# A change to a kernel

A Trainium2 kernel in Tile. Each change is traced through the code before it is run; then its result is given, and at the end why.

## The kernel

This version passes the check below.

~~~python
from contextlib import ExitStack
import concourse.bass as bass
import concourse.tile as tile
from concourse import mybir
from concourse.masks import make_identity
from concourse._compat import with_exitstack
F32 = mybir.dt.float32
U8 = mybir.dt.uint8
I32 = mybir.dt.int32
AF = mybir.ActivationFunctionType
ALU = mybir.AluOpType
AX = mybir.AxisListType
P = 128
LN_EPS = 1e-5
L2_EPS = 1e-12
SCALE = 8.0
MASKED = 1e30
BIG = 3e38
@with_exitstack
def kernel_body(ctx: ExitStack, tc: tile.TileContext, a: dict, out: bass.AP):
    nc = tc.nc
    x, lat = a["x"], a["ctx_1024"]
    B, S, D = x.shape
    M = lat.shape[1]
    wq, wkv, wo = a["L0_xattn_Wq"], a["L0_xattn_Wkv"], a["L0_xattn_Wo"]
    INNER = wq.shape[1]
    DH = 64
    H = INNER // DH
    NC = D // P
    NI = INNER // P
    NT = S // P
    NK = NT + 1
    KEYS = S + M
    E = a["L0_ffn_router_w"].shape[1]
    RH = a["L0_ffn_routed_w1"].shape[2]
    NS, _, SH = a["L0_ffn_shared_w1"].shape
    NRC = RH // P
    NTT = B * NT
    TB = 512
    NTB = B * S // TB
    TPB = TB // P
    NL = 2 * NTT + E - 1
    const = ctx.enter_context(tc.tile_pool(name="const", bufs=1))
    keep = ctx.enter_context(tc.tile_pool(name="keep", bufs=1))
    at = ExitStack()
    ac = at.enter_context(tc.tile_pool(name="ac", bufs=1))
    xs = []
    cs = []
    for b in range(B):
        xt = keep.tile([P, NT, D], F32, name=f"x{b}")
        for g in range(NT // 4):
            nc.sync.dma_start(
                out=xt[:, 4 * g : 4 * g + 4, :],
                in_=x[b, 4 * g * P : (4 * g + 4) * P, :].rearrange("(t p) d -> p t d", p=P),
            )
        xs.append(xt)
        ct = ac.tile([M, D], F32, name=f"c{b}")
        nc.scalar.dma_start(out=ct, in_=lat[b])
        cs.append(ct)
    wkv_sb = ac.tile([P, NC, 2 * INNER], F32, name="wkv_sb")
    nc.scalar.dma_start(out=wkv_sb, in_=wkv.rearrange("(c p) f -> p c f", p=P))
    wq_sb = ac.tile([P, NC, INNER], F32, name="wq_sb")
    nc.scalar.dma_start(out=wq_sb, in_=wq.rearrange("(c p) f -> p c f", p=P))
    wo_sb = ac.tile([P, NI, D], F32, name="wo_sb")
    nc.scalar.dma_start(out=wo_sb, in_=wo.rearrange("(c p) f -> p c f", p=P))
    rw_sb = const.tile([P, NC, E], F32, name="rw_sb")
    nc.scalar.dma_start(out=rw_sb, in_=a["L0_ffn_router_w"].rearrange("(c p) f -> p c f", p=P))
    def column(name):
        t = ac.tile([P, NC], F32, name=f"col_{name}")
        with nc.allow_non_contiguous_dma(reason="a short vector, one element per partition"):
            nc.gpsimd.dma_start(out=t, in_=a[name].rearrange("(c p) -> p c", p=P))
        return t
    def head_column(name):
        t = ac.tile([P, 1], F32, name=f"col_{name}")
        for r in range(P // DH):
            nc.gpsimd.dma_start(
                out=t[r * DH : (r + 1) * DH, :], in_=a[name].rearrange("(d o) -> d o", o=1)
            )
        return t
    def row(pool, name, n):
        t = pool.tile([P, n], F32, name=f"row_{name}")
        nc.gpsimd.dma_start(out=t, in_=a[name].partition_broadcast(P))
        return t
    lxw, lxb = column("L0_xattn_ln_x_w"), column("L0_xattn_ln_x_b")
    llw, llb = column("L0_xattn_ln_l_w"), column("L0_xattn_ln_l_b")
    qs, ks = head_column("L0_xattn_q_scale"), head_column("L0_xattn_k_scale")
    low, lob = row(ac, "L0_xattn_ln_o_w", D), row(ac, "L0_xattn_ln_o_b", D)
    ebias = row(const, "L0_ffn_expert_bias", E)
    ident = const.tile([P, P], F32, name="ident")
    make_identity(nc, ident)
    neghalf = const.tile([P, NT], F32, name="neghalf")
    nc.gpsimd.memset(neghalf, -0.5)
    revidx_i = const.tile([P, E], I32, name="revidx_i")
    nc.gpsimd.iota(revidx_i, pattern=[[-1, E]], base=E, channel_multiplier=0)
    revidx = const.tile([P, E], F32, name="revidx")
    nc.vector.tensor_copy(revidx, revidx_i)
    ones = const.tile([P, P], F32, name="ones")
    nc.gpsimd.memset(ones, 1.0)
    tri = const.tile([P, P], F32, name="tri")
    nc.gpsimd.affine_select(
        out=tri, in_=ones, pattern=[[1, P]], compare_op=ALU.is_gt, fill=0.0, base=0, channel_multiplier=-1
    )
    tileno_i = const.tile([P, NL], I32, name="tileno_i")
    nc.gpsimd.iota(tileno_i, pattern=[[1, NL]], base=0, channel_multiplier=0)
    tileno = const.tile([P, NL], F32, name="tileno")
    nc.vector.tensor_copy(tileno, tileno_i)
    upto = const.tile([P, NL], F32, name="upto")
    nc.vector.tensor_scalar(out=upto, in0=tileno, scalar1=float(P), scalar2=None, op0=ALU.mult)
    mbias = []
    for b in range(B):
        m32 = ac.tile([P, M // 4], I32, name=f"m32_{b}")
        nc.gpsimd.dma_start(out=m32, in_=a["mask"][b].partition_broadcast(P))
        mb = ac.tile([P, M + KEYS], F32, name=f"mbias{b}")
        nc.gpsimd.memset(mb[:, M:KEYS], 0.0)
        for o in (0, KEYS):
            nc.vector.tensor_scalar(
                out=mb[:, o : o + M], in0=m32.bitcast(U8), scalar1=1.0, scalar2=MASKED,
                op0=ALU.subtract, op1=ALU.mult,
            )
        mbias.append(mb)
    dram = ctx.enter_context(tc.tile_pool(name="dram", bufs=1, space=bass.MemoryType.DRAM))
    sorted_x = dram.tile([(NL + 1) * P, D], F32, name="sorted_x")
    sorted_y = dram.tile([NL * P, D], F32, name="sorted_y")
    for i in range(0, (NL + 1) * P, 4 * P):
        nc.sync.dma_start(
            out=sorted_x[i : i + 4 * P, :].rearrange("(p r) d -> p (r d)", p=P), in_=mbias[0][:, M:KEYS]
        )
    h2T = [keep.tile([P, NC, TB], F32, name=f"h2T{i}") for i in range(NTB)]
    h2 = dram.tile([NTT * P, D], F32, name="h2")
    def power(pool, o, v, tag, op, const_):
        n = o.shape[1]
        t = pool.tile([P, NT], F32, tag=tag, name=tag)[: o.shape[0], :n]
        nc.vector.tensor_scalar(out=t, in0=v, scalar1=const_, scalar2=None, op0=op)
        nc.gpsimd.tensor_tensor(out=o, in0=t, in1=neghalf[: o.shape[0], :n], op=ALU.pow)
    with at:
        kvp = at.enter_context(tc.tile_pool(name="kvp", bufs=1))
        big = at.enter_context(tc.tile_pool(name="big", bufs=4))
        prob = at.enter_context(tc.tile_pool(name="prob", bufs=4))
        wk = at.enter_context(tc.tile_pool(name="wk", bufs=2))
        sm = at.enter_context(tc.tile_pool(name="sm", bufs=4))
        ps_tp = at.enter_context(tc.tile_pool(name="ps_tp", bufs=2, space=bass.MemoryType.PSUM))
        ps_po = at.enter_context(tc.tile_pool(name="ps_po", bufs=1, space=bass.MemoryType.PSUM))
        NB = 5
        SCW = NB * TB
        MID = 2 * TB
        def stats(v, mv):
            st = sm.tile([P, nc.vector.BN_STATS_DIM], F32, tag="st", name="st")[: v.shape[0], :]
            nc.vector.bn_stats(out=st, in_=v)
            nc.vector.bn_aggr(out=mv, in_=st)
        kc = kvp.tile([P, NI, 2, M], F32, name="kc")
        nc.gpsimd.memset(kc, 0.0)
        def transposes_of(n):
            return ps_tp.tile([P, 4, P], F32, tag="tp", name=n)
        def normalized(b):
            xt, ct = xs[b], cs[b]
            xhT = big.tile([P, NC, KEYS], F32, tag="big", name="xhT")
            mv = sm.tile([P, NT, 2], F32, name="mv", bufs=2)
            for t in range(NT):
                stats(xt[:, t, :], mv[:, t, :])
            r1 = sm.tile([P, NT], F32, name="r1", bufs=2)
            power(sm, r1, mv[:, :, 1], "ve", ALU.add, LN_EPS)
            v2 = sm.tile([P, NT], F32, name="v2", bufs=2)
            nc.vector.tensor_tensor(out=v2, in0=mv[:, :, 1], in1=r1, op=ALU.mult)
            nc.vector.tensor_tensor(out=v2, in0=v2, in1=r1, op=ALU.mult)
            r2 = sm.tile([P, NT], F32, name="r2", bufs=2)
            power(sm, r2, v2, "ve", ALU.add, LN_EPS)
            nc.vector.tensor_tensor(out=r2, in0=r2, in1=r1, op=ALU.mult)
            for g in range(NT // 4):
                pst = [transposes_of(f"pst{c}") for c in range(NC)]
                for i in range(4):
                    t = 4 * g + i
                    xn = wk.tile([P, D], F32, tag="hn", name="xn", bufs=3)
                    nc.vector.tensor_scalar(
                        out=xn, in0=xt[:, t, :], scalar1=mv[:, t, 0:1], scalar2=r2[:, t : t + 1],
                        op0=ALU.subtract, op1=ALU.mult,
                    )
                    for c in range(NC):
                        nc.tensor.transpose(pst[c][:, i, :], xn[:, c * P : (c + 1) * P], ident)
                for c in range(NC):
                    nc.scalar.activation(
                        xhT[:, c, g * 4 * P : (g + 1) * 4 * P], pst[c].rearrange("p t k -> p (t k)"),
                        AF.Identity, bias=llb[:, c : c + 1], scale=llw[:, c : c + 1],
                    )
            mvc = sm.tile([P, 2], F32, name="mvc")[:M, :]
            stats(ct, mvc)
            rc = sm.tile([P, 1], F32, name="rc")[:M, :]
            power(sm, rc, mvc[:, 1:2], "ve", ALU.add, LN_EPS)
            cn = wk.tile([P, D], F32, tag="hn", name="cn", bufs=3)[:M, :]
            nc.vector.tensor_scalar(
                out=cn, in0=ct, scalar1=mvc[:, 0:1], scalar2=rc, op0=ALU.subtract, op1=ALU.mult
            )
            psc = transposes_of("psc")[:, :NC, :M]
            for c in range(NC):
                nc.tensor.transpose(psc[:, c, :], cn[:, c * P : (c + 1) * P], ident[:M, :M])
            for c in range(NC):
                nc.scalar.activation(
                    xhT[:, c, S:KEYS], psc[:, c, :], AF.Identity,
                    bias=lxb[:, c : c + 1], scale=lxw[:, c : c + 1],
                )
            return xhT
        def project(pp, xhT, cols, w, w0):
            for c in range(NC):
                nc.tensor.matmul(
                    pp, xhT[:, c, cols], w[:, c, w0 : w0 + INNER], start=(c == 0), stop=(c == NC - 1)
                )
        def l2_normed(pp):
            n = pp.shape[0]
            sq = wk.tile([P, INNER], F32, tag="sq", name="sq", bufs=1)[:n, :]
            nc.scalar.activation(sq, pp, AF.Square)
            ss = sm.tile([P, H], F32, name="ss")[:n, :]
            nc.vector.tensor_reduce(
                out=ss, in_=sq.rearrange("p (h d) -> p h d", d=DH), axis=AX.X, op=ALU.add
            )
            rn = sm.tile([P, H], F32, name="rn")[:n, :]
            power(sm, rn, ss, "se", ALU.max, L2_EPS * L2_EPS)
            nn = wk.tile([P, INNER], F32, tag="nn", name="nn", bufs=3)[:n, :]
            nc.vector.tensor_tensor(
                out=nn.rearrange("p (h d) -> p h d", d=DH),
                in0=pp.rearrange("p (h d) -> p h d", d=DH),
                in1=rn.unsqueeze(2).to_broadcast([n, H, DH]),
                op=ALU.mult,
            )
            return nn
        def transposed(nn):
            n = nn.shape[0]
            pt = transposes_of("pt")[:, :, :n]
            for c in range(NI):
                nc.tensor.transpose(pt[:, c, :], nn[:, c * P : (c + 1) * P], ident[:n, :n])
            return pt
        def projections(xhT, ps_pp):
            kT = kvp.tile([P, NI, S], F32, name="kT")
            qT = kvp.tile([P, NI, S], F32, name="qT")
            v = kvp.tile([P, NK, INNER], F32, name="v")
            def bank(n):
                return ps_pp.tile([P, INNER], F32, tag="pp", name="pp")[:n, :]
            late = []
            def finish():
                while late:
                    which, t, nn = late.pop(0)
                    pt = transposed(nn)
                    if t == NT:
                        for r in range(2):
                            rows = slice(r * DH, (r + 1) * DH)
                            nc.vector.tensor_scalar(
                                out=kc[rows, :, r, :], in0=pt[rows, :, :], scalar1=ks[rows, :],
                                scalar2=None, op0=ALU.mult,
                            )
                    elif which == "k":
                        nc.vector.tensor_scalar(
                            out=kT[:, :, t * P : (t + 1) * P], in0=pt, scalar1=ks, scalar2=None, op0=ALU.mult
                        )
                    else:
                        nc.scalar.activation(
                            qT[:, :, t * P : (t + 1) * P], pt, AF.Identity, bias=0.0, scale=qs
                        )
            for t in range(NK):
                cols = slice(t * P, min((t + 1) * P, KEYS))
                n = cols.stop - cols.start
                new = []
                pk = bank(n)
                project(pk, xhT, cols, wkv_sb, 0)
                new.append(("k", t, l2_normed(pk)))
                if t < NT:
                    pq = bank(n)
                    project(pq, xhT, cols, wq_sb, 0)
                    new.append(("q", t, l2_normed(pq)))
                pv = bank(n)
                project(pv, xhT, cols, wkv_sb, INNER)
                nc.scalar.copy(v[:n, t, :], pv)
                finish()
                late.extend(new)
            finish()
            return kT, qT, v
        TG = 2
        GW = TG * P
        NG = NT // TG
        def attended(b, g, oT):
            y_ps = ps_po.tile([P, TB], F32, tag="po", name="y_ps")
            for i in range(TG):
                for c in range(NI):
                    nc.tensor.matmul(
                        y_ps[:, i * D : (i + 1) * D], oT[:, c, i * P : (i + 1) * P], wo_sb[:, c, :],
                        start=(c == 0), stop=(c == NI - 1),
                    )
            y = wk.tile([P, TG, D], F32, tag="y", name="y", bufs=1)
            nc.scalar.copy(y.rearrange("p t d -> p (t d)"), y_ps)
            hns = []
            for i in range(TG):
                t = g * TG + i
                xt = xs[b][:, t, :]
                mv = sm.tile([P, 2], F32, name="mvo")
                stats(y[:, i, :], mv)
                r = sm.tile([P, 1], F32, name="ro")
                power(sm, r, mv[:, 1:2], "ve", ALU.add, LN_EPS)
                yn = wk.tile([P, D], F32, tag="yn", name="yn", bufs=1)
                nc.vector.tensor_scalar(
                    out=yn, in0=y[:, i, :], scalar1=mv[:, 0:1], scalar2=r, op0=ALU.subtract, op1=ALU.mult
                )
                nc.gpsimd.tensor_tensor(out=yn, in0=yn, in1=low, op=ALU.mult)
                nc.gpsimd.tensor_tensor(out=yn, in0=yn, in1=lob, op=ALU.add)
                nc.gpsimd.tensor_tensor(out=xt, in0=xt, in1=yn, op=ALU.add)
                mv2 = sm.tile([P, 2], F32, name="mv2")
                stats(xt, mv2)
                r2 = sm.tile([P, 1], F32, name="r2b")
                power(sm, r2, mv2[:, 1:2], "ve", ALU.add, LN_EPS)
                hn = wk.tile([P, D], F32, tag="hn", name="hn", bufs=3)
                nc.vector.tensor_scalar(
                    out=hn, in0=xt, scalar1=mv2[:, 0:1], scalar2=r2, op0=ALU.subtract, op1=ALU.mult
                )
                nc.sync.dma_start(out=h2[(b * NT + t) * P : (b * NT + t + 1) * P, :], in_=hn)
                hns.append((t, hn))
            def late():
                ph = transposes_of("ph")
                for i, (t, hn) in enumerate(hns):
                    for c in range(NC):
                        nc.tensor.transpose(ph[:, 2 * c + i, :], hn[:, c * P : (c + 1) * P], ident)
                t0 = (b * NT + g * TG) % TPB
                nc.scalar.copy(
                    h2T[(b * NT + g * TG) // TPB][:, :, t0 * P : t0 * P + GW],
                    ph.rearrange("p (c t) k -> p c (t k)", c=NC),
                )
            return late
        def attention(b, kT, qT, v, ps_sc, after):
            steps = [(g, j, i) for g in range(NG) for j in range(NI) for i in range(TG)]
            state = {}
            def scores(u, half):
                g, j, i = steps[u]
                t = g * TG + i
                q = qT[:, j, t * P : (t + 1) * P]
                if half == 0:
                    state["sc", u] = ps_sc.tile([P, SCW], F32, tag="sc", name="sc")
                sc = state["sc", u]
                for r in range(2):
                    rows = slice(r * DH, (r + 1) * DH)
                    o = half * TB + (0 if r == 0 else MID + TB)
                    nc.tensor.matmul(
                        sc[:, o : o + TB], q[rows, :], kT[rows, j, half * TB : (half + 1) * TB],
                        start=True, stop=True,
                    )
                if half == 0:
                    return
                mid = sc[:, MID : MID + TB].rearrange("p (a k) -> p a k", k=M)
                nc.tensor.matmul(mid[:, 0 :: TB // M - 1, :], q, kc[:, j, :, :], start=True, stop=True)
                if i == 0:
                    state["sums", g, j] = sm.tile([P, TG, 2], F32, name="sums")
                for r in range(2):
                    o = 0 if r == 0 else SCW - KEYS
                    p = prob.tile([P, KEYS], F32, tag="p", name="p")
                    nm = sm.tile([P, 1], F32, name="nm")
                    nc.vector.tensor_tensor_reduce(
                        out=p, in0=sc[:, o : o + KEYS], in1=mbias[b][:, M - r * M : M - r * M + KEYS],
                        scale=-SCALE, scalar=BIG, op0=ALU.add, op1=ALU.min, accum_out=nm,
                    )
                    nc.scalar.activation(
                        p, p, AF.Exp, bias=nm, scale=-1.0, accum_out=state["sums", g, j][:, i, r : r + 1]
                    )
                    state["p", u, r] = p
                del state["sc", u]
            def transpose_probs(u, k):
                g, j, i = steps[u]
                cols = slice(i * P, (i + 1) * P)
                if k == 0 and i == 0:
                    for r in range(2):
                        state["pT", g, j, r] = big.tile([P, NK, GW], F32, tag="big", name="pT")
                tp = transposes_of("tp")
                if k < 4:
                    r, c0 = k // 2, 4 * (k % 2)
                    p = state["p", u, r][:, r * M : r * M + S]
                    for c in range(4):
                        nc.tensor.transpose(tp[:, c, :], p[:, (c0 + c) * P : (c0 + c + 1) * P], ident)
                    dst = state["pT", g, j, r][:, c0 : c0 + 4, cols]
                    if k % 2 == 0:
                        nc.scalar.copy(dst, tp)
                    else:
                        nc.vector.tensor_copy(dst, tp)
                else:
                    for r in range(2):
                        p = state.pop(("p", u, r))
                        o = S if r == 0 else 0
                        nc.tensor.transpose(tp[:M, r, :], p[:, o : o + M], ident)
                    for r in range(2):
                        nc.scalar.copy(state["pT", g, j, r][:M, NT, cols], tp[:M, r, :])
            def weighted(g, j, c):
                n = P if c < NT else M
                if c == 0:
                    ri = sm.tile([P, TG, 2], F32, name="ri")
                    nc.vector.reciprocal(ri, state.pop(("sums", g, j)))
                    rw = wk.tile([P, TG, P], F32, tag="rw", name="rw", bufs=1)
                    nc.gpsimd.tensor_copy(
                        rw.rearrange("p t (r d) -> p (t r) d", d=DH),
                        ri.rearrange("p t r -> p (t r)").unsqueeze(2).to_broadcast([P, TG * 2, DH]),
                    )
                    rt = transposes_of("rt")
                    for i in range(TG):
                        nc.tensor.transpose(rt[:, i, :], rw[:, i, :], ident)
                    rb = wk.tile([P, GW], F32, tag="rb", name="rb", bufs=1)
                    nc.scalar.copy(rb, rt[:, :TG, :].rearrange("p t k -> p (t k)"))
                    state["rb"] = rb
                    state["po"] = ps_po.tile([P, TB], F32, tag="po", name="po")[:, :GW]
                po = state["po"]
                for r in range(2):
                    h = 2 * j + r
                    nc.tensor.matmul(
                        po[r * DH : (r + 1) * DH, :], v[:n, c, h * DH : (h + 1) * DH],
                        state["pT", g, j, r][:n, c, :], start=(c == 0), stop=(c == NK - 1),
                    )
                if c == NK - 1:
                    if j == 0:
                        state["oT"] = wk.tile([P, NI, GW], F32, tag="oT", name="oT")
                    nc.vector.tensor_tensor(
                        out=state["oT"][:, j, :], in0=po, in1=state.pop("rb"), op=ALU.mult
                    )
                    for r in range(2):
                        del state["pT", g, j, r]
            jobs = list(after)
            n = len(steps)
            scores(0, 0)
            scores(0, 1)
            for u in range(n + TG):
                if u < n:
                    transpose_probs(u, 0)
                    transpose_probs(u, 1)
                if u + 1 < n:
                    scores(u + 1, 0)
                if u < n:
                    transpose_probs(u, 2)
                    transpose_probs(u, 3)
                if u + 1 < n:
                    scores(u + 1, 1)
                if u < n:
                    transpose_probs(u, 4)
                if jobs:
                    more = jobs.pop(0)()
                    if more:
                        jobs.append(more)
                w = u // TG - 1
                if w >= 0:
                    g, j = divmod(w, NI)
                    half = (NK + 1) // 2
                    for c in range(0, half) if u % TG == 0 else range(half, NK):
                        weighted(g, j, c)
                    if u % TG == TG - 1 and j == NI - 1:
                        oT = state.pop("oT")
                        jobs.append(lambda g=g, oT=oT: attended(b, g, oT))
            return jobs
        left = []
        for b in range(B):
            with tc.manual_schedule(engines={mybir.EngineType.PE}):
                with tc.tile_pool(name="ps_pp", bufs=NB, space=bass.MemoryType.PSUM) as ps_pp:
                    kT, qT, v = projections(normalized(b), ps_pp)
                with tc.tile_pool(name="ps_sc", bufs=1, space=bass.MemoryType.PSUM) as ps_sc:
                    left = attention(b, kT, qT, v, ps_sc, left)
                while b == B - 1 and left:
                    more = left.pop(0)()
                    if more:
                        left.append(more)
    with ExitStack() as ff:
        wr = ff.enter_context(tc.tile_pool(name="wr", bufs=1))
        hp = ff.enter_context(tc.tile_pool(name="hp", bufs=1))
        rp = ff.enter_context(tc.tile_pool(name="rp", bufs=1))
        xp = ff.enter_context(tc.tile_pool(name="xp", bufs=3))
        yp = ff.enter_context(tc.tile_pool(name="yp", bufs=3))
        ps_h = ff.enter_context(tc.tile_pool(name="ps_h", bufs=2, space=bass.MemoryType.PSUM))
        ps_o = ff.enter_context(tc.tile_pool(name="ps_o", bufs=2, space=bass.MemoryType.PSUM))
        ps_t = ff.enter_context(tc.tile_pool(name="ps_t", bufs=2, space=bass.MemoryType.PSUM))
        sw12 = wr.tile([P, NC, 2, SH], F32, name="sw12")
        sw3 = wr.tile([P, SH // P, D], F32, name="sw3")
        for i, n in enumerate(("w1", "w2")):
            for c in range(NC):
                nc.sync.dma_start(out=sw12[:, c, i, :], in_=a[f"L0_ffn_shared_{n}"][0, c * P : (c + 1) * P, :])
        nc.sync.dma_start(out=sw3, in_=a["L0_ffn_shared_w3"][0].rearrange("(c p) f -> p c f", p=P))
        rw12 = wr.tile([P, NC, E, 2, RH], F32, name="rw12")
        rw3 = wr.tile([P, NRC, E, D], F32, name="rw3")
        for e0 in range(0, E, E // 2):
            es = slice(e0, e0 + E // 2)
            for c in range(NC):
                rows = slice(c * P, (c + 1) * P)
                for i, n in enumerate(("w1", "w2")):
                    nc.sync.dma_start(
                        out=rw12[:, c, es, i, :], in_=a[f"L0_ffn_routed_{n}"][es, rows, :].rearrange("e p f -> p e f")
                    )
                nc.sync.dma_start(
                    out=rw3[:, c, es, :], in_=a["L0_ffn_routed_w3"][es, rows, :].rearrange("e p f -> p e f")
                )
        every = [P, NTT, E]
        landed = mybir.DependencyInfo(mybir.DependencyClass.Sync, mybir.DependencyReason.DATA)
        def small(shape, name, dtype=F32, tag=""):
            return rp.tile(shape, dtype, name=name, tag=tag or name)
        def choose():
            pr = ps_h.tile([P, NTT, E], F32, tag="ph0", name="pr")
            for g in range(NTT):
                cols = slice((g % TPB) * P, (g % TPB + 1) * P)
                for c in range(NC):
                    nc.tensor.matmul(
                        pr[:, g, :], h2T[g // TPB][:, c, cols], rw_sb[:, c, :],
                        start=(c == 0), stop=(c == NC - 1),
                    )
            score = small(every, "score")
            nc.vector.tensor_scalar(
                out=score, in0=pr, scalar1=-1.0, scalar2=87.0, op0=ALU.mult, op1=ALU.min
            )
            nc.scalar.activation(score, score, AF.Exp)
            nc.vector.tensor_scalar(out=score, in0=score, scalar1=1.0, scalar2=None, op0=ALU.add)
            nc.vector.reciprocal(score, score)
            sel = small(every, "sel", tag="t0")
            nc.vector.tensor_tensor(
                out=sel, in0=score, in1=ebias.unsqueeze(1).to_broadcast(every), op=ALU.add
            )
            best = small([P, NTT], "best")
            hot = [small(every, f"hot{k}") for k in range(2)]
            for k in range(2):
                nc.vector.tensor_reduce(out=best, in_=sel, axis=AX.X, op=ALU.max)
                nc.vector.tensor_tensor(
                    out=hot[k], in0=sel, in1=best.unsqueeze(2).to_broadcast(every), op=ALU.is_equal
                )
                nc.vector.tensor_tensor(
                    out=hot[k], in0=hot[k], in1=revidx.unsqueeze(1).to_broadcast(every), op=ALU.mult
                )
                nc.vector.tensor_reduce(out=best, in_=hot[k], axis=AX.X, op=ALU.max)
                nc.vector.tensor_tensor(
                    out=hot[k], in0=hot[k], in1=best.unsqueeze(2).to_broadcast(every), op=ALU.is_equal
                )
                if k == 0:
                    nc.vector.scalar_tensor_tensor(
                        out=sel, in0=hot[0], scalar=-BIG, in1=sel, op0=ALU.mult, op1=ALU.add
                    )
            both = small(every, "both", tag="t1")
            nc.vector.tensor_tensor(out=both, in0=hot[0], in1=hot[1], op=ALU.add)
            return score, hot, both
        def place(score, hot, both):
            flat = both.rearrange("p g e -> p (g e)")
            before = ps_h.tile(every, F32, tag="ph1", name="before")
            nc.tensor.matmul(before.rearrange("p g e -> p (g e)"), tri, flat, start=True, stop=True)
            total = ps_h.tile(every, F32, tag="ph0", name="total")
            nc.tensor.matmul(total.rearrange("p g e -> p (g e)"), ones, flat, start=True, stop=True)
            cum = [small(every, f"cum{i}") for i in range(2)]
            nc.vector.tensor_copy(cum[0], total)
            src, step = 0, 1
            while step < NTT:
                dst = 1 - src
                nc.vector.tensor_copy(cum[dst][:, :step, :], cum[src][:, :step, :])
                nc.vector.tensor_tensor(
                    out=cum[dst][:, step:, :], in0=cum[src][:, step:, :], in1=cum[src][:, : NTT - step, :],
                    op=ALU.add,
                )
                src, step = dst, 2 * step
            cum = cum[src]
            more = small([P, E, NTT], "more", tag="t1")
            nc.vector.tensor_tensor(
                out=more, in0=cum[:, NTT - 1, :].unsqueeze(2).to_broadcast([P, E, NTT]),
                in1=upto[:, :NTT].unsqueeze(1).to_broadcast([P, E, NTT]), op=ALU.is_gt,
            )
            ends = [small([P, E], f"ends{i}") for i in range(2)]
            tiles = small([P, E], "tiles")
            nc.vector.tensor_reduce(out=tiles, in_=more, axis=AX.X, op=ALU.add)
            nc.vector.tensor_copy(ends[0], tiles)
            src, step = 0, 1
            while step < E:
                dst = 1 - src
                nc.vector.tensor_copy(ends[dst][:, :step], ends[src][:, :step])
                nc.vector.tensor_tensor(
                    out=ends[dst][:, step:], in0=ends[src][:, step:], in1=ends[src][:, : E - step], op=ALU.add
                )
                src, step = dst, 2 * step
            ends = ends[src]
            past = small([1, NL, E], "past")
            nc.vector.tensor_tensor(
                out=past, in0=ends[:1, :].unsqueeze(1).to_broadcast([1, NL, E]),
                in1=tileno[:1, :].unsqueeze(2).to_broadcast([1, NL, E]), op=ALU.is_le,
            )
            expert = small([1, NL], "expert")
            nc.vector.tensor_reduce(out=expert, in_=past, axis=AX.X, op=ALU.add)
            nc.vector.tensor_scalar(
                out=expert, in0=expert, scalar1=float(E - 1), scalar2=None, op0=ALU.min
            )
            expert_i = small([1, NL], "expert_i", I32)
            nc.vector.tensor_copy(expert_i, expert)
            first = small([P, E], "first")
            nc.vector.tensor_tensor(out=first, in0=ends, in1=tiles, op=ALU.subtract)
            nc.vector.tensor_scalar(out=first, in0=first, scalar1=float(P), scalar2=None, op0=ALU.mult)
            row_ = small(every, "row_")
            nc.vector.tensor_tensor(out=row_, in0=cum, in1=before, op=ALU.add)
            nc.vector.tensor_tensor(out=row_, in0=row_, in1=total, op=ALU.subtract)
            nc.vector.tensor_tensor(
                out=row_, in0=row_, in1=first.unsqueeze(1).to_broadcast(every), op=ALU.add
            )
            rows, gate = [], []
            for k in range(2):
                picked = small(every, "picked", tag="t1")
                nc.vector.tensor_tensor(out=picked, in0=hot[k], in1=row_, op=ALU.mult)
                r = small([P, NTT], f"rows{k}")
                nc.vector.tensor_reduce(out=r, in_=picked, axis=AX.X, op=ALU.add)
                ri = small([P, NTT], f"rows_i{k}", I32)
                nc.vector.tensor_copy(ri, r)
                rows.append(ri)
            for k in range(2):
                nc.vector.tensor_tensor(out=hot[k], in0=hot[k], in1=score, op=ALU.mult)
                gt = small([P, NTT], f"gate{k}")
                nc.vector.tensor_reduce(out=gt, in_=hot[k], axis=AX.X, op=ALU.add)
                gate.append(gt)
            return expert_i, rows, gate
        def shared_hidden(tb):
            gT = hp.tile([P, SH // P, TB], F32, name="gT")
            for f in range(SH // P):
                ph = []
                for i in range(2):
                    pi = ps_h.tile([P, TB], F32, tag=f"ph{i}", name=f"ph{i}")
                    for c in range(NC):
                        nc.tensor.matmul(
                            pi, sw12[:, c, i, f * P : (f + 1) * P], h2T[tb][:, c, :],
                            start=(c == 0), stop=(c == NC - 1),
                        )
                    ph.append(pi)
                sl = yp.tile([P, TB], F32, name="sl", bufs=2)
                nc.scalar.activation(sl, ph[0], AF.Silu)
                nc.vector.tensor_tensor(out=gT[:, f, :], in0=ph[1], in1=sl, op=ALU.mult)
            return gT
        def shared_out(tb, gT):
            for i in range(TPB):
                g = tb * TPB + i
                po = ps_o.tile([P, D], F32, tag="po", name="po2")
                for f in range(SH // P):
                    nc.tensor.matmul(
                        po, gT[:, f, i * P : (i + 1) * P], sw3[:, f, :],
                        start=(f == 0), stop=(f == SH // P - 1),
                    )
                xt = xs[g // NT][:, g % NT, :]
                nc.vector.tensor_tensor(out=xt, in0=po, in1=xt, op=ALU.add)
        def scatter(rows):
            made = []
            for g in range(NTT):
                hg = yp.tile([P, D], F32, tag="yg", name="hg")
                nc.scalar.dma_start(out=hg, in_=h2[g * P : (g + 1) * P, :])
                for k in range(2):
                    ins = nc.gpsimd.indirect_dma_start(
                        out=sorted_x[:, :], out_offset=bass.IndirectOffsetOnAxis(ap=rows[k][:, g : g + 1], axis=0),
                        in_=hg, in_offset=None,
                    ).ins
                    for other in made:
                        tc.declare_no_dep(ins, other, reason="rows of different tokens or choices")
                    made.append(ins)
            return made
        def routed(expert_i, scattered):
            xT, hid, gTs, es = {}, {}, {}, {}
            def enter(j):
                xr = xp.tile([P, D], F32, name="xr")
                ins = nc.sync.dma_start(out=xr, in_=sorted_x[j * P : (j + 1) * P, :]).ins
                for other in scattered:
                    tc.add_manual_dep(ins, other.name, landed, reason="any of them may write its rows")
                pt = ps_t.tile([P, NC, P], F32, tag="pt", name="ptx")
                for c in range(NC):
                    nc.tensor.transpose(pt[:, c, :], xr[:, c * P : (c + 1) * P], ident)
                xT[j] = xp.tile([P, NC, P], F32, name="xT")
                nc.scalar.copy(xT[j], pt)
            def first(j):
                if j % 8 == 0:
                    n = min(8, NL - j)
                    _, vals = nc.values_load_multi_w_load_instructions(
                        expert_i[:1, j : j + n], engines=[mybir.EngineType.PE], min_val=0, max_val=E - 1,
                        skip_runtime_bounds_check_because="a count of at most E ends, cut at E - 1",
                    )
                    for i in range(n):
                        es[j + i] = vals[i]
                ph = ps_h.tile([P, 2, RH], F32, tag=f"ph{j % 2}", name="phr")
                w = rw12.rearrange("p c e i f -> p c (e i f)")
                for c in range(NC):
                    nc.tensor.matmul(
                        ph.rearrange("p i f -> p (i f)"), xT[j][:, c, :],
                        w[:, c, bass.ds(es[j] * (2 * RH), 2 * RH)],
                        start=(c == 0), stop=(c == NC - 1),
                    )
                sl = xp.tile([P, RH], F32, name="slr")
                nc.scalar.activation(sl, ph[:, 0, :], AF.Silu)
                hid[j] = xp.tile([P, RH], F32, name="hid")
                nc.vector.tensor_tensor(out=hid[j], in0=ph[:, 1, :], in1=sl, op=ALU.mult)
            def turn(j):
                pt = ps_t.tile([P, NRC, P], F32, tag="pt", name="ptg")
                for f in range(NRC):
                    nc.tensor.transpose(pt[:, f, :], hid[j][:, f * P : (f + 1) * P], ident)
                gTs[j] = xp.tile([P, NRC, P], F32, name="gTr")
                nc.vector.tensor_copy(gTs[j], pt)
            def second(j):
                po = ps_o.tile([P, D], F32, tag="po", name="por")
                w = rw3.rearrange("p c e d -> p c (e d)")
                for f in range(NRC):
                    nc.tensor.matmul(
                        po, gTs[j][:, f, :], w[:, f, bass.ds(es[j] * D, D)],
                        start=(f == 0), stop=(f == NRC - 1),
                    )
                y = yp.tile([P, D], F32, name="y")
                nc.scalar.copy(y, po)
                nc.sync.dma_start(out=sorted_y[j * P : (j + 1) * P, :], in_=y)
            for j in range(-2, NL + 1):
                if 0 <= j + 2 < NL:
                    enter(j + 2)
                if 0 <= j + 1 < NL:
                    first(j + 1)
                if 0 <= j < NL:
                    turn(j)
                if 0 <= j - 1 < NL:
                    second(j - 1)
        def gather(rows, gate, g):
            xt = xs[g // NT][:, g % NT, :]
            for k in range(2):
                y = yp.tile([P, D], F32, name="yg")
                nc.gpsimd.indirect_dma_start(
                    out=y, out_offset=None, in_=sorted_y[:, :],
                    in_offset=bass.IndirectOffsetOnAxis(ap=rows[k][:, g : g + 1], axis=0),
                )
                nc.vector.scalar_tensor_tensor(
                    out=xt, in0=y, scalar=gate[k][:, g : g + 1], in1=xt, op0=ALU.mult, op1=ALU.add
                )
        def store(g):
            nc.sync.dma_start(
                out=out[g // NT, (g % NT) * P : (g % NT + 1) * P, :], in_=xs[g // NT][:, g % NT, :]
            )
        with tc.manual_schedule(engines={mybir.EngineType.PE}):
            marks = choose()
            gT = shared_hidden(0)
            expert_i, rows, gate = place(*marks)
            scattered = scatter(rows)
            shared_out(0, gT)
            for tb in range(1, NTB // 2):
                shared_out(tb, shared_hidden(tb))
            routed(expert_i, scattered)
            for g in range(NTT):
                gather(rows, gate, g)
            for g in range(NTT // 2):
                store(g)
            for tb in range(NTB // 2, NTB):
                shared_out(tb, shared_hidden(tb))
                for i in range(TPB):
                    store(tb * TPB + i)
_INS = [
    "x", "ctx_1024", "mask_BxS2_bk0",
    "L0_xattn_ln_x_w", "L0_xattn_ln_x_b", "L0_xattn_ln_l_w", "L0_xattn_ln_l_b",
    "L0_xattn_Wq", "L0_xattn_Wkv", "L0_xattn_q_scale", "L0_xattn_k_scale", "L0_xattn_Wo",
    "L0_xattn_ln_o_w", "L0_xattn_ln_o_b",
    "L0_ffn_router_w", "L0_ffn_expert_bias",
    "L0_ffn_shared_w1", "L0_ffn_shared_w2", "L0_ffn_shared_w3",
    "L0_ffn_routed_w1", "L0_ffn_routed_w2", "L0_ffn_routed_w3",
]
def kernel(**inputs):
    import numpy as _np
    import concourse.bacc as _bacc
    import concourse.tile as _tile
    from concourse import mybir as _mybir
    from concourse.bass_utils import run_bass_kernel_spmd as _run
    nc = _bacc.Bacc("TRN2", target_bir_lowering=False, num_devices=1)
    arrays, args = {}, {}
    for name in _INS:
        v = _np.ascontiguousarray(inputs[name])
        if v.dtype == _np.bool_:
            v = v.view(_np.int32)
        arrays[f"in_{name}_dram"] = v
        args[name] = nc.dram_tensor(
            f"in_{name}_dram", v.shape, _mybir.dt.from_np(v.dtype), kind="ExternalInput"
        ).ap()
    args["mask"] = args.pop("mask_BxS2_bk0")
    out = nc.dram_tensor("out_0_dram", arrays["in_x_dram"].shape, F32, kind="ExternalOutput").ap()
    with _tile.TileContext(nc) as tc:
        kernel_body(tc, args, out)
    r = _run(nc, [arrays], core_ids=[0])
    return r.results[0]["out_0_dram"]
~~~

## The check

Each version is built for the chip and then run in the instruction-level simulator with its race detector on. The run must end, and the outputs must be finite and agree with the reference within bounds. A version can fail by a data race, a semaphore race, a deadlock, NaN or inf, wrong values, a read of memory that it has not written, or a refusal by the build. The simulator fills memory that was never written with NaN and refuses most reads of bytes that still belong to an earlier tile. Tile gives a tile its slot at its first write; tiles of one tag take their slots in the order in which the code first writes them, while other ready work may be reordered; a deadlock over slots is found when the kernel is built.

## Change 1, to the kernel above

~~~diff
--- before.py
+++ after.py
@@ -134,8 +134,9 @@
         nc.gpsimd.tensor_tensor(out=o, in0=t, in1=neghalf[: o.shape[0], :n], op=ALU.pow)
     with at:
         kvp = at.enter_context(tc.tile_pool(name="kvp", bufs=1))
-        big = at.enter_context(tc.tile_pool(name="big", bufs=4))
-        prob = at.enter_context(tc.tile_pool(name="prob", bufs=4))
+        xp_ = at.enter_context(tc.tile_pool(name="xp_", bufs=1))
+        big = at.enter_context(tc.tile_pool(name="big", bufs=2))
+        prob = at.enter_context(tc.tile_pool(name="prob", bufs=2))
         wk = at.enter_context(tc.tile_pool(name="wk", bufs=2))
         sm = at.enter_context(tc.tile_pool(name="sm", bufs=4))
         ps_tp = at.enter_context(tc.tile_pool(name="ps_tp", bufs=2, space=bass.MemoryType.PSUM))
@@ -149,11 +150,13 @@
             nc.vector.bn_aggr(out=mv, in_=st)
         kc = kvp.tile([P, NI, 2, M], F32, name="kc")
         nc.gpsimd.memset(kc, 0.0)
+        vc = kvp.tile([P, NI, 2, DH], F32, name="vc")
+        nc.gpsimd.memset(vc, 0.0)
         def transposes_of(n):
             return ps_tp.tile([P, 4, P], F32, tag="tp", name=n)
         def normalized(b):
             xt, ct = xs[b], cs[b]
-            xhT = big.tile([P, NC, KEYS], F32, tag="big", name="xhT")
+            xhT = xp_.tile([P, NC, KEYS + M], F32, name="xhT")
             mv = sm.tile([P, NT, 2], F32, name="mv", bufs=2)
             for t in range(NT):
                 stats(xt[:, t, :], mv[:, t, :])
@@ -193,10 +196,11 @@
             for c in range(NC):
                 nc.tensor.transpose(psc[:, c, :], cn[:, c * P : (c + 1) * P], ident[:M, :M])
             for c in range(NC):
-                nc.scalar.activation(
-                    xhT[:, c, S:KEYS], psc[:, c, :], AF.Identity,
-                    bias=lxb[:, c : c + 1], scale=lxw[:, c : c + 1],
-                )
+                for o in (S, KEYS):
+                    nc.scalar.activation(
+                        xhT[:, c, o : o + M], psc[:, c, :], AF.Identity,
+                        bias=lxb[:, c : c + 1], scale=lxw[:, c : c + 1],
+                    )
             return xhT
         def project(pp, xhT, cols, w, w0):
             for c in range(NC):
@@ -230,7 +234,7 @@
         def projections(xhT, ps_pp):
             kT = kvp.tile([P, NI, S], F32, name="kT")
             qT = kvp.tile([P, NI, S], F32, name="qT")
-            v = kvp.tile([P, NK, INNER], F32, name="v")
+            v = kvp.tile([P, NT, INNER], F32, name="v")
             def bank(n):
                 return ps_pp.tile([P, INNER], F32, tag="pp", name="pp")[:n, :]
             late = []
@@ -264,9 +268,16 @@
                     pq = bank(n)
                     project(pq, xhT, cols, wq_sb, 0)
                     new.append(("q", t, l2_normed(pq)))
-                pv = bank(n)
-                project(pv, xhT, cols, wkv_sb, INNER)
-                nc.scalar.copy(v[:n, t, :], pv)
+                pv = bank(P)
+                project(pv, xhT, slice(t * P, (t + 1) * P), wkv_sb, INNER)
+                if t < NT:
+                    nc.scalar.copy(v[:, t, :], pv)
+                else:
+                    for r in range(2):
+                        rows = slice(r * DH, (r + 1) * DH)
+                        nc.scalar.copy(
+                            vc[rows, :, r, :], pv[rows, :].rearrange("p (j r d) -> p j r d", r=2, d=DH)[:, :, r, :]
+                        )
                 finish()
                 late.extend(new)
             finish()
@@ -341,77 +352,84 @@
                     return
                 mid = sc[:, MID : MID + TB].rearrange("p (a k) -> p a k", k=M)
                 nc.tensor.matmul(mid[:, 0 :: TB // M - 1, :], q, kc[:, j, :, :], start=True, stop=True)
-                if i == 0:
-                    state["sums", g, j] = sm.tile([P, TG, 2], F32, name="sums")
+                if i == 0 and j == 0:
+                    state["sums", g] = sm.tile([P, TG, NI, 2], F32, name="sums", bufs=3)
+                both = prob.tile([P, 2 * KEYS], F32, tag="p", name="p")
+                state["p", u] = both
                 for r in range(2):
                     o = 0 if r == 0 else SCW - KEYS
-                    p = prob.tile([P, KEYS], F32, tag="p", name="p")
+                    p = both[:, r * KEYS : (r + 1) * KEYS]
                     nm = sm.tile([P, 1], F32, name="nm")
                     nc.vector.tensor_tensor_reduce(
                         out=p, in0=sc[:, o : o + KEYS], in1=mbias[b][:, M - r * M : M - r * M + KEYS],
                         scale=-SCALE, scalar=BIG, op0=ALU.add, op1=ALU.min, accum_out=nm,
                     )
                     nc.scalar.activation(
-                        p, p, AF.Exp, bias=nm, scale=-1.0, accum_out=state["sums", g, j][:, i, r : r + 1]
-                    )
-                    state["p", u, r] = p
+                        p, p, AF.Exp, bias=nm, scale=-1.0, accum_out=state["sums", g][:, i, j, r : r + 1]
+                    )
                 del state["sc", u]
-            def transpose_probs(u, k):
+            def transpose_probs(u, r):
                 g, j, i = steps[u]
+                both = state["p", u]
+                if r == 0 and i == 0:
+                    state["pT", g, j] = big.tile([P, 2 * NT + 1, GW], F32, tag="big", name="pT")
+                pT = state["pT", g, j]
                 cols = slice(i * P, (i + 1) * P)
-                if k == 0 and i == 0:
-                    for r in range(2):
-                        state["pT", g, j, r] = big.tile([P, NK, GW], F32, tag="big", name="pT")
-                tp = transposes_of("tp")
-                if k < 4:
-                    r, c0 = k // 2, 4 * (k % 2)
-                    p = state["p", u, r][:, r * M : r * M + S]
+                p = both[:, r * (KEYS + M) : r * (KEYS + M) + S]
+                for k in range(2):
+                    tp = transposes_of("tp")
                     for c in range(4):
-                        nc.tensor.transpose(tp[:, c, :], p[:, (c0 + c) * P : (c0 + c + 1) * P], ident)
-                    dst = state["pT", g, j, r][:, c0 : c0 + 4, cols]
-                    if k % 2 == 0:
+                        nc.tensor.transpose(tp[:, c, :], p[:, (4 * k + c) * P : (4 * k + c + 1) * P], ident)
+                    dst = pT[:, r * NT + 4 * k : r * NT + 4 * k + 4, cols]
+                    if k == 0:
                         nc.scalar.copy(dst, tp)
                     else:
                         nc.vector.tensor_copy(dst, tp)
+            def transpose_context(u):
+                g, j, i = steps[u]
+                tp = transposes_of("tp")
+                nc.tensor.transpose(tp[:, 0, :], state.pop(("p", u))[:, S : S + 2 * M], ident)
+                nc.scalar.copy(state["pT", g, j][:, 2 * NT, i * P : (i + 1) * P], tp[:, 0, :])
+            def weighted(g, j, c):
+                if c == 0:
+                    state["po"] = ps_po.tile([P, TB], F32, tag="po", name="po")[:, :GW]
+                po = state["po"]
+                pT = state["pT", g, j]
+                if c == NT:
+                    nc.tensor.matmul(
+                        po, vc[:, j, :, :].rearrange("p r d -> p (r d)"), pT[:, 2 * NT, :], start=False, stop=True
+                    )
                 else:
                     for r in range(2):
-                        p = state.pop(("p", u, r))
-                        o = S if r == 0 else 0
-                        nc.tensor.transpose(tp[:M, r, :], p[:, o : o + M], ident)
-                    for r in range(2):
-                        nc.scalar.copy(state["pT", g, j, r][:M, NT, cols], tp[:M, r, :])
-            def weighted(g, j, c):
-                n = P if c < NT else M
-                if c == 0:
-                    ri = sm.tile([P, TG, 2], F32, name="ri")
-                    nc.vector.reciprocal(ri, state.pop(("sums", g, j)))
-                    rw = wk.tile([P, TG, P], F32, tag="rw", name="rw", bufs=1)
-                    nc.gpsimd.tensor_copy(
-                        rw.rearrange("p t (r d) -> p (t r) d", d=DH),
-                        ri.rearrange("p t r -> p (t r)").unsqueeze(2).to_broadcast([P, TG * 2, DH]),
-                    )
-                    rt = transposes_of("rt")
-                    for i in range(TG):
-                        nc.tensor.transpose(rt[:, i, :], rw[:, i, :], ident)
-                    rb = wk.tile([P, GW], F32, tag="rb", name="rb", bufs=1)
-                    nc.scalar.copy(rb, rt[:, :TG, :].rearrange("p t k -> p (t k)"))
-                    state["rb"] = rb
-                    state["po"] = ps_po.tile([P, TB], F32, tag="po", name="po")[:, :GW]
-                po = state["po"]
-                for r in range(2):
-                    h = 2 * j + r
-                    nc.tensor.matmul(
-                        po[r * DH : (r + 1) * DH, :], v[:n, c, h * DH : (h + 1) * DH],
-                        state["pT", g, j, r][:n, c, :], start=(c == 0), stop=(c == NK - 1),
-                    )
+                        h = 2 * j + r
+                        nc.tensor.matmul(
+                            po[r * DH : (r + 1) * DH, :], v[:, c, h * DH : (h + 1) * DH],
+                            pT[:, r * NT + c, :], start=(c == 0), stop=False,
+                        )
                 if c == NK - 1:
                     if j == 0:
                         state["oT"] = wk.tile([P, NI, GW], F32, tag="oT", name="oT")
-                    nc.vector.tensor_tensor(
-                        out=state["oT"][:, j, :], in0=po, in1=state.pop("rb"), op=ALU.mult
-                    )
-                    for r in range(2):
-                        del state["pT", g, j, r]
+                    nc.scalar.copy(state["oT"][:, j, :], po)
+                    del state["pT", g, j]
+            def divided(g, oT):
+                ri = sm.tile([P, TG, NI, 2], F32, name="ri", bufs=2)
+                nc.vector.reciprocal(ri, state.pop(("sums", g)))
+                rw = wk.tile([P, TG, NI, P], F32, tag="rw", name="rw", bufs=1)
+                nc.gpsimd.tensor_copy(
+                    rw.rearrange("p t j (r d) -> p (t j r) d", d=DH),
+                    ri.rearrange("p t j r -> p (t j r)").unsqueeze(2).to_broadcast([P, TG * H, DH]),
+                )
+                def late():
+                    for i in range(TG):
+                        rt = transposes_of("rt")
+                        for j in range(NI):
+                            nc.tensor.transpose(rt[:, j, :], rw[:, i, j, :], ident)
+                        rb = wk.tile([P, NI, P], F32, tag="rb", name="rb", bufs=2)
+                        nc.scalar.copy(rb, rt)
+                        dst = oT[:, :, i * P : (i + 1) * P]
+                        nc.gpsimd.tensor_tensor(out=dst, in0=dst, in1=rb, op=ALU.mult)
+                    return lambda: attended(b, g, oT)
+                return late
             jobs = list(after)
             n = len(steps)
             scores(0, 0)
@@ -419,16 +437,11 @@
             for u in range(n + TG):
                 if u < n:
                     transpose_probs(u, 0)
-                    transpose_probs(u, 1)
                 if u + 1 < n:
                     scores(u + 1, 0)
-                if u < n:
-                    transpose_probs(u, 2)
-                    transpose_probs(u, 3)
-                if u + 1 < n:
                     scores(u + 1, 1)
                 if u < n:
-                    transpose_probs(u, 4)
+                    transpose_probs(u, 1)
                 if jobs:
                     more = jobs.pop(0)()
                     if more:
@@ -439,9 +452,12 @@
                     half = (NK + 1) // 2
                     for c in range(0, half) if u % TG == 0 else range(half, NK):
                         weighted(g, j, c)
+                if u < n:
+                    transpose_context(u)
+                if w >= 0:
                     if u % TG == TG - 1 and j == NI - 1:
                         oT = state.pop("oT")
-                        jobs.append(lambda g=g, oT=oT: attended(b, g, oT))
+                        jobs.append(lambda g=g, oT=oT: divided(g, oT))
             return jobs
         left = []
         for b in range(B):
~~~

### Trace

**Step 1. The hunks in order.**
- Pools: adds `xp_` (1 buffer); `big` and `prob` go from 4 to 2 buffers.
- New `vc` `[P, NI, 2, DH]`, zeroed. `xhT` moves to `xp_` and is M columns wider.
- Context activation is written twice, at columns S and KEYS.
- `v` loses its ninth block; `pv` always has 128 rows; at t = NT it goes to `vc`.
- `sums` becomes one tile per g (3 buffers); `p` holds both heads; `pT` is `[P, 2*NT+1, GW]` for both heads.
- `transpose_probs(u, r)`, `transpose_context(u)`, a changed `weighted`, and a new `divided` with its `late`.
- Loop order changes; the finished job is now `divided`.

**Step 2. Shapes.** `pst` and the `ph` rearrange with `TG*D` = 512 give D = 256, NC = 2. The four-wide `transposes_of` tiles give INNER = 512, NI = 4, H = 8. Two groups of four tiles per head give NT = 8, S = 1024. `rows` in the context branch and `mid[:, 0 :: TB // M - 1, :]` picking two blocks fit M = 64, so KEYS = 1088 and SCW = 2560. NK = 9, NG = 4, n = 32.

**Step 3. Is every column of `xhT` written before `pv` at t = 8 reads 1024:1152?** Tiles 0..7 write 0:1024; `for o in (S, KEYS)` writes 1024:1088 and 1088:1152. `pk` still reads only 1024:1088. Rows 0..63 and 64..127 of `pv` therefore both hold the context values.

**Step 4. `vc`.** For r = 1 the copy reads `pv[64:128]` viewed as (j r d) = 4, 2, 64, picks r = 1, and writes `vc[64:128, :, 1, :]`. Partitions agree and ScalarE may read PSUM. The off-diagonal blocks keep the memset zeros, also in the second batch, which overwrites the same diagonal blocks. Nothing is left unwritten.

**Step 5. Layout of `p`.** r = 0 fills 0:1088 (1024 sequence, then 64 context). r = 1 fills 1088:2176, with context first, as `sc[:, 1472:]` starts with mid block 7. `transpose_probs` reads 0:1024 and 1152:2176. `transpose_context` reads 1024:1152, both contexts, so partitions 0..63 of `pT[:, 16]` are head 0 and 64..127 head 1. This matches `vc`. The bias slices are unchanged and aligned.

**Step 6. Does the wide matmul break the accumulation?** At c = 0, r = 0 starts quadrants 0 and 1, r = 1 quadrants 2 and 3, all 256 columns. By the Trainium skill's PSUM page, a start clears only the quadrants it writes, and a later matmul without it adds where the bit is set. The c = 8 matmul, `start=False`, covers all 128 partitions and the same 256 columns with every bit set. It adds. TensorE matmuls complete in order. `v[:, c]` is read only for c = 0..7.

**Step 7. Slots of `p` and `pT`.** p(0) is written before the loop, p(1) at u = 0. p(2), at u = 1, needs p(0), last read by `transpose_context(0)` at the end of u = 0. In the middle, p(17) is written at u = 16 and takes p(15), released at u = 15. For pair w, `pT` is first written at u = 2w and last read at u = 2w+3; pair w+2 starts at 2w+4. Two slots suffice, and no PE instruction waits on a later one. The last pair, w = 15, ends at u = 33.

**Step 8. Can `y_ps` deadlock against an open `po`, with one slot and fixed PE order?** `po` opens at even u after the jobs and closes at odd u. Group g ends at u = 8g+9; `divided` runs at 8g+10, its `late` at 8g+11, `attended` at 8g+12, its transposes at 8g+13. `attended` is at an even u, before `weighted` opens `po`. In the next batch the left job runs at u = 0, 1, 2, 3: `attended` at 2, again ahead of `weighted`. The final drain follows each returned callable while no `po` is open. The parity holds.

**Step 9. Other lifetimes.** `oT(g)` is first written at 8g+3 and last read at 8g+12; `oT(g+2)` needs a slot at 8g+19. `sums(g)` is written from u = 8g-1 and read at 8g+10, when `sums(g+1)` is live and g+2 starts at 8g+15; three slots are enough. `rw` has one slot: written at 8g+10, read at 8g+11, next written at 8g+18. `state` and `b` are bound per `attention` call, so leftover closures find the right sums.

**Step 10. Division.** `ri` flattens to 16 values, matching `[P, TG * H, DH]`. Transposing `rw[:, i, j, :]` puts (r d) on partitions and tokens on columns, as in `oT[:, j, i*P:...]`. `nc.gpsimd.tensor_tensor(out=dst, in0=dst, in1=rb...)` has only SBUF operands. `attended` reads `oT` after that multiply through tracked dependencies. Dividing after the sum gives the same value.

**Step 11. PSUM.** 2 (`tp`) + 1 (`po`) + 5 (`pp` or `sc`) = 8 banks, as allowed.

**Step 12. SBUF.** B and E are not printed. With B = 2, E = 16, per partition:
- keep 32768; ac 2048+8192+4096+4096+128+64+2048+128+9216 = 30016.
- kvp 3×16384+2048+2048 = 53248.
- wk 3072+2048+6144+2048+1024+8192+4096+4096 = 30720.
- `xp_` 9216, `big` 34816, `prob` 17408.
- const 1568+320+576 = 2464.
- sm, rounded to 32 B, taking the `bn_stats` tile as at most 32 B: 2176, `sums` 192 and `ri` 128 included.

The total is 212832. The Trainium skill's SBUF page gives about 208 KiB usable, leaving next to nothing. E = 8 leaves more; B = 1 leaves a lot. B = 3 would have overflowed before the change too, and E = 32 would not fit the expert weights beside `keep`. It fits narrowly on these sizes.

**Step 13. Weighing.** Data flow, slots and job parity all close. The riskiest new access is the full-height c = 8 matmul onto two half-height groups; it is closed by `start=(c == 0)` on both halves over the same columns. The remaining risk is the tight SBUF total, which would be a build refusal. The forecast is a pass.

Verdict before the run: it passes the check (chance of passing: 77 in 100).

### Result

The version passed the check.

## Why change 1 passed

A near version deadlocked:

~~~text
DeadlockException: Deadlock detected!
Tile y_ps_1322 (needed by I-1323, InstMatmult from kernel.py::292) is waiting for a slot of tag 'po' of pool 'ps_po' (bufs=1); all of that tag's slots are held by po_1308.
If the tiles on a line above must be live at the same time, raise bufs= for their tag or give some of them another tag.
  line 777, in kernel: with _tile.TileContext(nc) as tc:
~~~

From that version to this one:

~~~diff
--- before.py
+++ after.py
@@ -443,4 +443,8 @@
                 if u < n:
                     transpose_probs(u, 1)
+                if jobs:
+                    more = jobs.pop(0)()
+                    if more:
+                        jobs.append(more)
                 w = u // TG - 1
                 if w >= 0:
@@ -451,8 +455,4 @@
                 if u < n:
                     transpose_context(u)
-                if jobs:
-                    more = jobs.pop(0)()
-                    if more:
-                        jobs.append(more)
                 if w >= 0:
                     if u % TG == TG - 1 and j == NI - 1:
~~~

The tightest place is tag `po` of `ps_po`, `bufs=1`, shared by `y_ps` and the accumulator of `weighted`. PE order is fixed by `manual_schedule`. `po` is first written at even u, when `c == 0`, and is read out at odd u by `nc.scalar.copy(state["oT"][:, j, :], po)`.

Group g appends `divided` at u = 8g+9. The chain then pops `divided` at 8g+10, its `late` at 8g+11 and `attended` at 8g+12, an even u. What keeps this right is that `more = jobs.pop(0)()` stands before the loop that calls `weighted(g, j, c)`. `y_ps` then gets the slot between the previous `po` and the next.

The near version popped the job after `weighted` and `transpose_context(u)`. For g = 0, at u = 12, `weighted` had opened a `po` whose closing matmuls come at u = 13, behind the `y_ps` matmul in PE order. The message says this: `y_ps_1322` waits for tag `po`, held by `po_1308`. That this is g = 0 is likely; the message does not give u.

The deciding rule is one slot plus fixed PE order, from the code and the message. The full-height `start=False` matmul is also sound: by the PSUM skill page it adds where the bits are set, and both halves set all 256 columns.

The trace in hindsight. The forecast was right. Step 8 decided it: `attended` at 8g+12, an even u, "before `weighted` opens `po`", and at u = 2 of the next batch. The near run confirms that this position is what matters. The SBUF sum recounts to 212832 bytes against about 208 KiB, with next to nothing free. Steps 2 and 12 inferred or assumed sizes that are not printed: D, INNER, S, M, B, E and the `bn_stats` width. The pass settles that the build finds space, not the exact margin. It also settles the simulator's view of the accumulation in step 6; a chip run was not run.

To carry over. When a change lengthens or moves a chain of deferred jobs that share a one-slot PSUM tag with an accumulation spanning two loop trips in fixed PE order, recount the trip at which each job runs and whether it comes before the accumulation opens or while it is open.
